# A change to a kernel

A Trainium2 kernel in raw Bass. Each change is traced through the code before it is run; then its result is given, and at the end why.

## The inputs

From the reference program:

~~~python
kernel_name = 'mk_gnn_resnorm_d4_gnn_r16_31a1ea'
~~~

The reference program's inputs, by name, type and shape:

~~~text
x: float32 [3125, 64]
src: int32 [103125]
dst: int32 [103125]
edge_attr_16: float32 [103125, 16]
edge_type_16: int32 [103125]
edge_type_4: int32 [103125]
edge_weight1: float32 [103125, 1]
L0_gnn_We: float32 [16, 64]
L0_gnn_be: float32 [64]
L0_gnn_W1: float32 [64, 64]
L0_gnn_b1: float32 [64]
L0_gnn_W2: float32 [64, 64]
L0_gnn_b2: float32 [64]
L1_gnn_We1: float32 [64, 128]
L1_gnn_as_e1: float32 [8, 16]
L1_gnn_ad_e1: float32 [8, 16]
L1_gnn_b_e1: float32 [128]
L1_gnn_bn1_g: float32 [128]
L1_gnn_bn1_b: float32 [128]
L1_gnn_We2: float32 [128, 256]
L1_gnn_as_e2: float32 [8, 32]
L1_gnn_ad_e2: float32 [8, 32]
L1_gnn_b_e2: float32 [32]
L1_gnn_Wd1: float32 [32, 128]
L1_gnn_as_d1: float32 [8, 16]
L1_gnn_ad_d1: float32 [8, 16]
L1_gnn_b_d1: float32 [128]
L1_gnn_bn2_g: float32 [128]
L1_gnn_bn2_b: float32 [128]
L1_gnn_Wd2: float32 [128, 512]
L1_gnn_as_d2: float32 [8, 64]
L1_gnn_ad_d2: float32 [8, 64]
L1_gnn_b_d2: float32 [64]
L2_gnn_W: float32 [4, 64, 64]
L2_gnn_b: float32 [4, 64]
L2_gnn_w_ih: float32 [192, 64]
L2_gnn_w_hh: float32 [192, 64]
L2_gnn_b_ih: float32 [192]
L2_gnn_b_hh: float32 [192]
L3_gnn_weight: float32 [16, 64, 64]
~~~

## The kernel

This version passes the check below. Parts that the changes do not touch are left out, as marked.

~~~python
from contextlib import ExitStack
import concourse.bass as bass
from concourse import mybir
ALU = mybir.AluOpType
ACT = mybir.ActivationFunctionType
AX = mybir.AxisListType.X
F32 = mybir.dt.float32
I32 = mybir.dt.int32
BF16 = mybir.dt.bfloat16
N, E, D = 3125, 103125, 64
NB = 25
NP = NB * 128
ACW = NP + 128
NS = 31
HALF = 50
NT = 806
NTP = 812
SP, SL = 116, 896
K = 13
# ... lines 20 to 25 left out
KG = 16
GR = [(c, min(KG, NT - c)) for c in range(0, NT, KG)]
NGR = len(GR)
SPL = 4064
class Sig:
    def __init__(self, sem, step=1):
        self.sem, self.step, self.sent, self.taken = sem, step, 0, 0
    def one(self):
        self.sent += self.step
        return self.sem, self.step
    def now(self):
        return self.sem, self.sent
# ... lines 38 to 40 left out
def build(nc, I, out):
    with ExitStack() as ctx:
# ... lines 43 to 52 left out
        ps = [ctx.enter_context(nc.psum_tensor(f"ps{i}", [128, 512], F32)) for i in range(8)]
        V, A, T = sig("dve_done"), sig("act_done"), sig("pe_done")
        t2v, t2a, a2v = sig("pe_for_dve"), sig("pe_for_act"), sig("act_for_dve")
# ... lines 56 to 58 left out
        ones = sb("ones", [1, 128])
# ... lines 60 to 65 left out
        xn = sb("xn", [128, NB, D])
        pool = sb("pool", [128, NP + 1600 + 18716])
        xT = pool[:, 0:NP]
        wl = pool[:, NP:NP + 1600]
        arena = pool[:, NP + 1600:NP + 1600 + 18716]
        ACC = sb("ACC", [128, 5 * SPL])
        acc4 = ACC[:, 0:4 * ACW].rearrange("p (i n) -> p i n", i=4)
        acc = acc4[:, 0, :]
# ... lines 74 to 83 left out
        onec = sb("onec", [128, 1])
# ... lines 85 to 87 left out
        node = sb("node", [128, NB], I32)
# ... lines 89 to 91 left out
        fpair = aux[:, 50:100].rearrange("p (b k) -> p b k", k=2)
# ... lines 93 to 101 left out
        cnt_d = dram("cnt_d", (NS << 21, 1), BF16)
        cnt4 = cnt_d.rearrange("(b p j c) o -> b p (j c o)", b=NS, p=128, c=128)
        key_d = dram("key_d", (SP, SL))
        flag_d = dram("flag_d", (4096, 2))
        cidx = arena[:, 17500:17500 + NT].bitcast(I32)
        cmul = arena[:, 10816:10816 + NT]
        cval = arena[:, 18306:18306 + 403].bitcast(BF16)
# ... lines 109 to 117 left out
        filled, flag0, flagged, counted = dsig("cnt_filled"), dsig("flag_zeroed"), dsig("flagged"), dsig("counted")
        counted_ready = sig("counts_ready")
# ... lines 120 to 123 left out
        mark = {}
# ... lines 125 to 143 left out
        def vector_carry(ends, back):
# ... lines 145 to 153 left out
            if back:
                v.tensor_tensor_scan(out=rv(cr[:, 0:SP - 1]), data0=rv(frow[0:1, 1, 1:SP]), data1=rv(er[:, 1:SP]),
                                     initial=0.0, op0=ALU.mult, op1=ALU.add).then_inc(*V.one())
            else:
                v.tensor_tensor_scan(out=cr[:, 1:SP], data0=frow[0:1, 0, 0:SP - 1], data1=er[:, 0:SP - 1],
                                     initial=0.0, op0=ALU.mult, op1=ALU.add).then_inc(*V.one())
# ... lines 160 to 304 left out
        def tensor_prep():
            t.wait_ge(*const.now())
            t.wait_ge(*mark["brow"])
            for i, (lo, hi) in enumerate(HALVES):
                mm = t.matmul(ps[i][:, 0:hi - lo], ones[0:1, 0:128], brow[:, lo:hi], start=True, stop=True)
            mm.then_inc(*t2v.one())
            t.wait_ge(*mark["cb"])
            for k in range(2):
                mm = t.transpose(ps[2][0:8, SP * k:SP * (k + 1)], cb[:, 8 * k:8 * k + 8], ident[0:SP, 0:SP])
# ... lines 314 to 321 left out
            for c0, m in ((0, 4), (4, 3)):
                for c in range(c0, c0 + m):
                    mm = t.transpose(ps[c0 // 4][:, SP * (c - c0):SP * (c - c0) + SP],
# ... lines 325 to 335 left out
        def sync_prep():
            s.dma_start(srcT[:, :], I["srcT"][:, :]).then_inc(*lists.one())
            s.dma_start(dstT[:, :], I["dstT"][:, :]).then_inc(*lists.one())
            s.dma_start(cst[:, :], I["cst"][:, :]).then_inc(*lists.one())
            s.dma_start(dst0[:, :], I["dst0"][:, :]).then_inc(*lists.one())
            s.dma_start(dstS, I["dstS"][:, :]).then_inc(*lists.one())
            s.dma_start(xn[:, :, :], I["x"].rearrange("(b p) f -> p b f", p=128)).then_inc(*lists.one())
            s.dma_start(xT[0:D, :], I["xT"][:, :]).then_inc(*lists.one())
            s.dma_start(srcS, I["srcS"][:, :]).then_inc(*srcs_in.one())
            s.dma_start(endT[:, :].bitcast(I32), I["dstN"][:, :]).then_inc(*next_in.one())
# ... lines 346 to 354 left out
        def vector_windows(gi):
            s0 = gi * K // 4 * 4
# ... lines 357 to 361 left out
        def vector_add_windows(gi, FA, o, added):
            regs = vector_windows(gi)
            for c, (k0, m) in enumerate(CHUNKS):
                bk = (NC_ * gi + c) % 6
                v.wait_ge(o["mm"].sem, NC_ * gi + c + 1)
                for i in range(m):
# ... lines 368 to 371 left out
                    add = v.tensor_tensor(out=win, in0=win, in1=ps[bk][0:FA, 128 * i:128 * i + 128], op=ALU.add)
                    add.then_inc(*(added.one() if i == m - 1 else V.one()))
        def gpsimd_gather(table, idx, gb, arrived, o):
            for gi in range(NG):
                b = gi % 2
                if gi >= 2:
                    g.wait_ge(o["mm"].sem, NC_ * (gi - 1))
                for k in range(K):
                    c = gi * K + k
                    g.indirect_dma_start(
                        out=gb[b][:, k, :], out_offset=None, in_=table,
                        in_offset=bass.IndirectOffsetOnAxis(ap=idx[:, c:c + 1], axis=0)).then_inc(*arrived[b].one())
        def vector_onehot(gi, oh, o):
            b = gi % 2
            if gi >= 2:
                v.wait_ge(o["mm"].sem, NC_ * (gi - 1))
# ... lines 388 to 390 left out
        def tensor_products(gi, msg, oh, FA, o, added):
            b = gi % 2
            for c, (k0, m) in enumerate(CHUNKS):
# ... lines 394 to 396 left out
                for i in range(m):
                    mm = t.matmul(ps[u % 6][0:FA, 128 * i:128 * i + 128], msg[:, k0 + i, :], oh[b][:, k0 + i, :],
                                  start=True, stop=True)
                mm.then_inc(*o["mm"].one())
# ... lines 401 to 409 left out
        def vector_layernorm():
# ... lines 411 to 415 left out
            v.tensor_reduce(out=mu, in_=xn[:, :, :], axis=AX, op=ALU.add).then_inc(*V.one())
# ... lines 417 to 419 left out
            v.tensor_tensor(out=xn[:, :, :], in0=xn[:, :, :], in1=br(mu), op=ALU.subtract).then_inc(*V.one())
            v.wait_ge(*V.now())
            v.tensor_tensor(out=sq, in0=xn[:, :, :], in1=xn[:, :, :], op=ALU.mult).then_inc(*V.one())
            v.wait_ge(*V.now())
            v.tensor_reduce(out=var, in_=sq, axis=AX, op=ALU.add).then_inc(*V.one())
# ... lines 425 to 430 left out
            v.tensor_tensor(out=xn[:, :, :], in0=xn[:, :, :], in1=br(rs), op=ALU.mult).then_inc(*V.one())
# ... lines 432 to 435 left out
        def vector_to_T():
            for j, b0 in enumerate(range(0, NB, 4)):
                nb = min(4, NB - b0)
                v.wait_ge(*t2v.next())
                v.tensor_copy(xT[0:D, 128 * b0:128 * (b0 + nb)], ps[j % 4][0:D, 0:128 * nb]).then_inc(*V.one())
                mark["toT", j] = V.now()
        def tensor_to_T():
            t.wait_ge(*mark["normed"])
            for j, b0 in enumerate(range(0, NB, 4)):
                nb = min(4, NB - b0)
                if j >= 4:
                    t.wait_ge(*mark["toT", j - 4])
                for b in range(b0, b0 + nb):
                    mm = t.transpose(ps[j % 4][0:D, 128 * (b - b0):128 * (b - b0) + 128], xn[:, b, :], ident[:, :])
                mm.then_inc(*t2v.one())
        def vector_add_transposed():
            for j, b0 in enumerate(range(0, NB, 8)):
                nb = min(8, NB - b0)
                v.wait_ge(*t2v.next())
                v.tensor_tensor(out=xn[:, b0:b0 + nb, :], in0=xn[:, b0:b0 + nb, :],
                                in1=ps[j % 4][:, 0:D * nb].rearrange("p (b f) -> p b f", f=D),
                                op=ALU.add).then_inc(*V.one())
        def tensor_add_transposed(src):
            for j, b0 in enumerate(range(0, NB, 8)):
                nb = min(8, NB - b0)
                for b in range(b0, b0 + nb):
                    mm = t.transpose(ps[j % 4][:, D * (b - b0):D * (b - b0) + D], src[0:D, 128 * b:128 * b + 128],
                                     ident[0:D, 0:D])
                mm.then_inc(*t2v.one())
        def norm_and_transpose():
            vector_layernorm()
            vector_to_T()
# ... lines 468 to 474 stand in the diff
        eam = sig("l0_edge_mm")
        o_m = 2 * K * 64 + 2 * K * 128
# ... lines 477 to 483 stand in the diff
            v.wait_ge(*V.now())
            v.wait_ge(*key_out.now())
            for j in range(2):
# ... lines 487 to 492 stand in the diff
                v.wait_ge(eam.sem, gi + 1)
                v.wait_ge(arrived_l0[b].sem, 16 * K * (gi // 2 + 1))
                if gi >= 2:
# ... lines 496 to 503 left out
                if gi < NGR:
                    vector_segments(gi)
                if gi:
                    vector_add_windows(gi - 1, 65, o_l0, added_l0)
            vector_add_windows(NG - 1, 65, o_l0, added_l0)
        def scalar_l0():
            a.wait_ge(*mark["l0_ready"])
            for gi in range(NG):
                b = gi % 2
                if gi >= 2:
                    a.wait_ge(o_l0["mm"].sem, NC_ * (gi - 1))
                a.wait_ge(*mark["l0_pre", gi])
                a.activation(mb[b][:, :, 0:64], gb0[b], ACT.Relu).then_inc(*o_l0["msg"].one())
        def tensor_l0():
            t.wait_ge(*w0.now())
            for gi in range(NG):
# ... lines 520 to 523 left out
                for k in range(K):
                    mm = t.matmul(ps[6 + k // 8][:, 64 * (k % 8):64 * (k % 8) + 64], ea[b][:, 128 * k:128 * k + 128],
                                  We, start=True, stop=True)
                mm.then_inc(*eam.one())
# ... lines 528 to 540 stand in the diff
                b = gi % 2
                if gi >= 2:
                    s.wait_ge(eam.sem, gi - 1)
                s.dma_start(ea[b], I["eaT"][:, gi * K * 128:(gi + 1) * K * 128]).then_inc(*ea_in[b].one())
                sync_multiplicity(gi)
                sync_segments(gi)
        def gpsimd_l0():
# ... lines 548 to 553 stand in the diff
        tensor_l0()
        gpsimd_l0()
        L = "L1_gnn_"
        gat_w = dsig("gat_w")
        def sync_weights(kin, C, W_in, as_in, ad_in):
            HC = 8 * C
            s.dma_start(wl[0:kin, 0:HC], W_in[:, :]).then_inc(*gat_w.one())
            for o, x in ((512, as_in), (1024, ad_in)):
# ... lines 562 to 570 stand in the diff
            mark["cum"] = V.now()
            v.wait_ge(*t2v.next())
            v.tensor_copy(start[:, :], ps[7][:, 0:NB]).then_inc(*V.one())
            mark["cum_copied"] = V.now()
            v.wait_ge(*V.now())
            v.tensor_scalar(first2[:, :], start[:, :], 7, None, ALU.logical_shift_right).then_inc(*V.one())
            v.tensor_copy(cval, cmul).then_inc(*counted_ready.one())
            v.wait_ge(*V.now())
            v.tensor_tensor(out=node[:, :], in0=node[:, :], in1=first2[:, :], op=ALU.add).then_inc(*V.one())
            v.wait_ge(*V.now())
            v.tensor_scalar(low[:, :], start[:, :], 127, None, ALU.bitwise_and).then_inc(*V.one())
            v.memset(fpair[:, :, 0:1], 1.0).then_inc(*V.one())
            v.wait_ge(*V.now())
            v.tensor_scalar(fpair[:, :, 1], low[:, :], 0.0, None, ALU.is_equal).then_inc(*V.one())
            v.scalar_tensor_tensor(out=start[:, :], in0=low[:, :], scalar=float(NTP), in1=first2[:, :], op0=ALU.mult,
                                   op1=ALU.add).then_inc(*V.one())
            mark["fslot"] = mark["start"] = V.now()
            for j, b0 in enumerate(range(0, NB, 8)):
                nb = min(8, NB - b0)
                v.wait_ge(*t2v.next())
                v.tensor_tensor(out=xn[:, b0:b0 + nb, :], in0=xn[:, b0:b0 + nb, :],
# ... lines 592 to 594 left out
        def scalar_l0_end():
            for i, (c, w) in enumerate(CHP):
                a.wait_ge(*t2a.next())
# ... lines 598 to 623 stand in the diff
        s.wait_ge(*mark["mlp", 3])
        sync_weights(64, 16, I[L + "We1"], I[L + "as_e1"], I[L + "ad_e1"])
        barrier()
        packed, eT, mxT = sig("gat_packed"), sig("gat_eT"), sig("gat_maxT")
        logit, prob, wready = sig("gat_logit"), sig("gat_prob"), sig("gat_weighted")
# ... lines 629 to 635 left out
        flag_in, slot_out = dsig("flag_in"), dsig("slot_out")
        scale_mm, scaled, turned, turn_out = sig("gat_scale_mm"), sig("gat_scaled"), sig("gat_turned"), sig("gat_turn_out")
        slot_hot, slot_mm, slot_add = sig("gat_slot_hot"), sig("gat_slot_mm"), sig("gat_slot_add")
# ... lines 639 to 659 stand in the diff
            s.dma_start(frs, flag_d[0:SPL, 0:1].rearrange("s o -> o s")).then_inc(*flag_in.one())
            s.dma_start(grs, flag_d[0:SPL, 1:2].rearrange("s o -> o s")).then_inc(*flag_in.one())
        def sync_slot_rows(gi):
# ... lines 663 to 669 left out
        def vector_slot_map(gi):
            if gi == 3:
                v.wait_ge(flag_in.sem, 32)
                v.tensor_tensor_scan(out=nrow, data0=onec[0:1, 0:1].to_broadcast([1, SPL]), data1=frs, initial=-1.0,
# ... lines 674 to 677 left out
            elif gi == 7:
                v.wait_ge(*V.now())
                v.tensor_copy(winS[:, 0:NS], nrow[:, 0:SW].rearrange("o (b c) -> o b c", c=128)[:, :, 0]).then_inc(*V.one())
# ... lines 681 to 686 left out
        def vector_slot_nodes():
            v.wait_ge(*t2v.next())
            v.tensor_copy(relS[:, 0:NS], ps[7][:, 0:NS]).then_inc(*V.one())
            v.wait_ge(*V.now())
            v.tensor_tensor(out=relS[:, 0:NS], in0=relS[:, 0:NS], in1=ps[6][:, 0:NS], op=ALU.subtract).then_inc(*V.one())
            v.wait_ge(*V.now())
        def tensor_slot_nodes():
            t.wait_ge(*tile_out.now())
            for b in range(NS):
                t.matmul(ps[7][:, b:b + 1], nrow[:, 128 * b:128 * b + 128], onec[0:1, 0:1], start=True, stop=True)
# ... lines 697 to 703 stand in the diff
            HC = 8 * C
            RW = HC + 8
            M, NPL, MX = PLANES[C]
            RS = M * NPL
# ... lines 708 to 713 stand in the diff
            dtb = dram(name + "_d", (NP, 8))
            hb = arena[:, 0:NB * RW].rearrange("p (b f) -> p b f", f=RW)
            pr = arena[0:kin, NB * RW:NB * RW + HC]
            wa = arena[0:kin, NB * RW + HC:NB * RW + HC + 16]
            CB = 512 // HC
            chunks = [(b0, min(CB, NB - b0)) for b0 in range(0, NB, CB)]
            sco = ps[4][:, 0:16 * NB].rearrange("p (b k) -> p b k", k=16)
            ini = small[:, 96:152].rearrange("p (j h) -> p j h", h=8)
            iniT = small[:, 152:208]
# ... lines 723 to 728 stand in the diff
                x.sent for x in (scale_mm, scaled, turned, turn_out, slot_hot, slot_mm, slot_add))
            g0 = [x.sent for x in gat_g]
            l0 = [x.sent for x in lists_g]
# ... lines 732 to 734 left out
            def sync_table():
                if layer == 0:
# ... lines 737 to 740 left out
                for b0, n in STORES:
                    for i, (c0, m) in enumerate(chunks):
                        if c0 < b0 + n and c0 + m > b0:
                            s.wait_ge(*mark["row_h", i])
                    s.dma_start(ht[128 * b0:128 * (b0 + n), :].rearrange("(b p) f -> p b f", p=128),
                                hb[:, b0:b0 + n, :]).then_inc(*tab.one())
# ... lines 747 to 750 left out
            def vector_table():
                v.wait_ge(*weights)
                v.wait_ge(*V.now())
                for k, vec in ((0, av), (1, dv)):
# ... lines 755 to 757 left out
                    v.tensor_reduce(out=wa[:, 8 * k:8 * k + 8], in_=pr.rearrange("p (h c) -> p h c", h=8),
                                    axis=AX, op=ALU.add).then_inc(*V.one())
                mark["wa"] = V.now()
                v.wait_ge(*t2v.next())
# ... lines 762 to 765 left out
                for i, (b0, n) in enumerate(chunks):
                    if i % 2:
                        v.wait_ge(*t2v.next())
# ... lines 769 to 774 left out
                if RS > RW + 8:
                    v.memset(gbr[:, :, RW:RS], 0.0).then_inc(*V.one())
                v.wait_ge(*t2v.next())
                v.tensor_copy(iniT, ps[4][:, 448:504]).then_inc(*V.one())
                v.wait_ge(*V.now())
            def scalar_table():
                for i, (b0, n) in enumerate(chunks):
                    if i % 2 == 0:
                        a.wait_ge(*t2a.next())
                        a.activation(hb[:, b0:b0 + n, 8:RW],
# ... lines 785 to 787 left out
            def tensor_table():
                t.wait_ge(*weights)
                t.wait_ge(*mark["wa"])
                for b in range(NB):
                    mm = t.matmul(ps[4][:, 16 * b:16 * b + 16], xT[0:kin, 128 * b:128 * b + 128], wa,
                                  start=True, stop=True)
                mm.then_inc(*t2v.one())
                for i, (b0, n) in enumerate(chunks):
                    if i >= 7:
                        t.wait_ge(*mark["row_h", i - 7])
                    for b in range(b0, b0 + n):
                        mm = t.matmul(ps[BK[i % 7]][:, HC * (b - b0):HC * (b - b0 + 1)], xT[0:kin, 128 * b:128 * b + 128],
                                      w, start=True, stop=True)
                    mm.then_inc(*(t2v if i % 2 else t2a).one())
                for i in range(max(len(chunks) - 7, 0), len(chunks)):
                    t.wait_ge(*mark["row_h", i])
                t.wait_ge(*mark["row_s"])
# ... lines 805 to 812 stand in the diff
                for b in range(NB):
                    if b == 8:
                        g.wait_ge(gat_d.sem, d0_ + 16)
                        for j in range(7):
                            g.indirect_dma_start(out=ini[:, j, :], out_offset=None, in_=dtb,
                                                 in_offset=bass.IndirectOffsetOnAxis(ap=dst0[:, j:j + 1], axis=0)
                                                 ).then_inc(*ini_in.one())
                    rows = min(128, N + 1 - 128 * b)
                    g.indirect_dma_start(
                        out=edge_d, out_offset=bass.IndirectOffsetOnAxis(ap=start[0:rows, b:b + 1], axis=0),
                        in_=sdn[0:rows, b, :], in_offset=None).then_inc(*gat_sc.one())
            RT = 32 if C == 64 else 48
            OHT = 24 if C == 64 else 32
# ... lines 826 to 857 left out
            def vector_edge_logits(gi):
# ... lines 859 to 863 left out
                v.tensor_tensor_scan(out=e, data0=sg[:, 0:128], data1=ps[7][0:r, 128:256], initial=iniT[0:r, gi:gi + 1],
# ... lines 865 to 870 left out
                v.tensor_tensor_scan(out=fw[0:r, :], data0=sg[:, 0:128], data1=e, initial=-BIG, op0=ALU.add,
                                     op1=ALU.max).then_inc(*V.one())
                v.wait_ge(*V.now())
                v.tensor_tensor_scan(out=rv(ml[0:r, :]), data0=rv(sg[:, 1:129]), data1=rv(fw[0:r, :]), initial=-BIG,
# ... lines 875 to 877 left out
            def vector_edge_weights(gi):
                b, (c, n) = gi % 2, GR[gi]
                rows = gbr[:, c % RT:c % RT + n, :]
                v.wait_ge(mxT.sem, mx0 + gi + 1)
                v.tensor_tensor(out=rows[:, :, 0:8], in0=ps[6][:, 0:8 * n].rearrange("p (k h) -> p k h", h=8),
                                in1=wsT[:, c:c + n].unsqueeze(2).to_broadcast([128, n, 8]), op=ALU.mult).then_inc(*V.one())
                v.tensor_tensor(out=rows[:, :, mxc:mxc + 8],
                                in0=ps[6][:, 128:128 + 8 * n].rearrange("p (k h) -> p k h", h=8),
                                in1=endT[:, c:c + n].unsqueeze(2).to_broadcast([128, n, 8]), op=ALU.mult).then_inc(*V.one())
# ... lines 887 to 895 stand in the diff
                vector_edge_onehot(*hs[0])
                vector_edge_logits(gi)
                if len(hs) > 1:
                    vector_edge_onehot(*hs[1])
            def vector_pass():
                vector_edge_prepare(0)
                for gi in range(NGR):
                    vector_edge_weights(gi)
                    if gi + 1 < NGR:
                        vector_edge_prepare(gi + 1)
                    if layer == 0:
# ... lines 907 to 912 left out
            def planes(tile):
                st, k = tile // S, tile % S
                if C == 16:
                    return [ps[2 * (st % R) + k // 2][0:M, 256 * (k % 2):256 * (k % 2) + 256]]
                if C == 32:
                    return [ps[2 * (st % R) + k][0:M, 0:384]]
                return [ps[2 * (st % R) + k][0:M, 0:512], ps[4 + st % R][0:M, 128 * k:128 * k + 128]]
            def scalar_slots(tile, reg):
# ... lines 921 to 929 left out
                if C == 64:
                    a.activation(win[:, 0:4, bass.ds(reg, 128)], pl[0].rearrange("p (i c) -> p i c", c=128),
                                 ACT.Copy).then_inc(*A.one())
                    a.activation(win[:, 4, bass.ds(reg, 128)], pl[1], ACT.Copy).then_inc(*(tile_out if last else A).one())
                else:
                    a.activation(win[:, 0:NPL, bass.ds(reg, 128)], pl[0].rearrange("p (i c) -> p i c", c=128),
                                 ACT.Copy).then_inc(*(tile_out if last else A).one())
            def scalar_pass():
                a.wait_ge(*mark["sums_zero"])
                scalar_exp(0)
                for gi in range(NGR):
                    c, n = GR[gi]
                    _, regs = nc.values_load_multi_w_load_instructions(
                        dstT[0:1, c:c + n], engines=[mybir.EngineType.Activation], min_val=0, max_val=N,
# ... lines 944 to 950 stand in the diff
                t.wait_ge(lists_g[b].sem, l0[b] + 32 * (gi // 2 + 1))
                t.transpose(ps[7][0:8 * n, 128:256], sdl[:, b, 0:8 * n], ident[:, :])
                t.wait_ge(packed.sem, pk0 + gi + 1)
                t.transpose(ps[7][0:8 * n, 0:128], sc[:, b, 0:8 * n], ident[:, :]).then_inc(*eT.one())
# ... lines 955 to 961 left out
            def tensor_tile(tile):
                if tile % 8 == 0:
                    t.wait_ge(wready.sem, wr0 + half_no[tile] + 1)
# ... lines 965 to 968 left out
                for i in range(NPL):
                    o = pl[i // 4][:, 128 * (i % 4):128 * (i % 4) + 128]
                    mm = t.matmul(o, gbr[:, tile % RT, M * i:M * i + M], oh, start=True, stop=True)
                if tile % S == S - 1 or tile == NT - 1:
                    mm.then_inc(*tile_mm.one())
            def tensor_pass():
                tensor_turn_scores(0)
# ... lines 976 to 986 stand in the diff
                for gi in range(NGR):
                    c0, n = GR[gi]
                    for c in range(c0, c0 + n):
                        if c >= RT and c % S == 0:
                            g.wait_ge(tile_mm.sem, tm0 + set_of(c - RT))
                        g.indirect_dma_start(
# ... lines 993 to 1004 stand in the diff
                if layer == 0:
                    for x in fseg_out:
                        s.wait_ge(*x.now())
                for gi in range(NGR):
# ... lines 1009 to 1013 left out
                    if layer == 0:
# ... lines 1015 to 1031 left out
            def sync_slots():
                s.wait_ge(*tile_mm.now())
                s.wait_ge(*wready.now())
                s.wait_ge(*slot_out.now())
                for j, o in ((1, negS), (0, conS), (2, lastS)):
                    s.dma_start(o, slot_d[j, 0:o.shape[1]].partition_broadcast(8)).then_inc(*slots_in.one())
                if dst is not None:
                    s.dma_start(small[0:C, 0:1], dst[1].unsqueeze(1)).then_inc(*gat_b.one())
                else:
                    for j, x in enumerate(bn):
                        s.dma_start(small[:, j:j + 1], x.unsqueeze(1)).then_inc(*bn_in.one())
# ... lines 1043 to 1080 left out
            def vector_merge():
# ... lines 1082 to 1084 left out
                for j in range(len(CHS) + 1):
# ... lines 1086 to 1092 left out
                    for b in blocks(j - 1):
                        if b >= 2:
                            v.wait_ge(slot_mm.sem, smm0 + b - 1)
# ... lines 1096 to 1101 left out
            def vector_slot_add(b):
# ... lines 1103 to 1107 left out
                v.wait_ge(slot_mm.sem, smm0 + b + 1)
# ... lines 1109 to 1112 left out
            def scalar_merge():
                for b in range(NS):
                    a.wait_ge(turned.sem, tn0 + b + 1)
                    if b >= 2:
                        a.wait_ge(slot_mm.sem, smm0 + b - 1)
                    a.activation(ybuf[b % 2][:, 0:nout], ps[3 + b % 2][:, 0:nout], ACT.Copy).then_inc(*turn_out.one())
            def tensor_node(b):
# ... lines 1120 to 1123 left out
                t.matmul(ps[5 + b % 2][0:nout, 0:128], ybuf[b % 2][:, 0:nout], shot[b % 2], start=True,
                         stop=True).then_inc(*slot_mm.one())
            def tensor_merge_slots():
# ... lines 1127 to 1129 left out
                for j in range(len(CHS) + 1):
                    if j < len(CHS):
                        c, w_ = CHS[j]
                        for i in range(NPL):
# ... lines 1134 to 1136 left out
                            t.matmul(ps[n % 3][0:M, 0:w_], hx[C][:, M * p:M * p + M], den[:, c:c + w_], start=True,
                                     stop=True).then_inc(*scale_mm.one())
                    for b in blocks(j - 1):
# ... lines 1140 to 1142 left out
                        for i in range(NPL):
                            mm = t.matmul(ps[3 + b % 2][:, 0:nout], A5[0:M, i, 128 * b:128 * b + 128],
                                          sel[C][0:M, nout * i:nout * i + nout], start=(i == 0), stop=(i == NPL - 1))
                        mm.then_inc(*turned.one())
                        if b:
                            tensor_node(b - 1)
                tensor_node(NS - 1)
            def vector_mean():
                if dst is not None:
                    v.wait_ge(gat_b.sem, b0_ + 16)
                    v.wait_ge(*slot_add.now())
                    v.tensor_scalar(dst[0][0:C, 0:NP], nsum[0:C, 0:NP], 0.125, small[0:C, 0:1], ALU.mult,
                                    ALU.add).then_inc(*V.one())
            vector_slots()
            sync_slots()
            scalar_shares()
# ... lines 1159 to 1164 stand in the diff
            barrier()
        def batchnorm():
            p = small[:, 0:8]
            part = small[:, 16:41]
            x = nsum[:, 0:N]
            o = xT[:, 0:N]
            def vector_bn():
# ... lines 1172 to 1174 left out
                v.tensor_reduce(out=part, in_=x.rearrange("p (b n) -> p b n", b=25), axis=AX,
                                op=ALU.add).then_inc(*V.one())
                v.wait_ge(*V.now())
                v.tensor_reduce(out=p[:, 3:4], in_=part, axis=AX, op=ALU.add).then_inc(*V.one())
# ... lines 1179 to 1185 left out
                v.tensor_reduce(out=part, in_=o.rearrange("p (b n) -> p b n", b=25), axis=AX,
                                op=ALU.add).then_inc(*V.one())
                v.wait_ge(*V.now())
                v.tensor_reduce(out=p[:, 4:5], in_=part, axis=AX, op=ALU.add).then_inc(*V.one())
# ... lines 1190 to 1196 left out
                v.memset(xT[:, N:NP], 0.0).then_inc(*V.one())
# ... lines 1198 to 1219 left out
        for dst_, src_ in ((ew, "ewT"), (idx16, "et16T")):
            s.dma_start(dst_, I[src_][:, :]).then_inc(*idx_in.one())
# ... lines 1222 to 1224 left out
        r_, z_, n_ = (gates[:, 512 * j:512 * (j + 1)].rearrange("p (a c) -> p a c", a=2) for j in range(3))
# ... lines 1226 to 1233 left out
        NR = len(ring)
        cnt_in = [dsig(f"cnt{j}_in") for j in range(NR)]
        half_mm, y_sum, merge_mm, win_add = sig("half_mm"), sig("slot_sum"), sig("merge_mm"), sig("window_add")
        def sync_l2_prep():
            s.dma_start(wc[0:D, :], I["L2_W"][:, :]).then_inc(*w2.one())
            s.dma_start(wc[D:D + 1, :], I["L2_gnn_b"].rearrange("t e -> (t e)").unsqueeze(0)).then_inc(*w2.one())
            s.dma_start(wih, I["L2_wih"][:, :]).then_inc(*w2.one())
            s.dma_start(whh, I["L2_whh"][:, :]).then_inc(*w2.one())
            s.dma_start(bih, I["L2_bih"][:, :]).then_inc(*w2.one())
            s.dma_start(bhh, I["L2_bhh"][:, :]).then_inc(*w2.one())
        def vector_l2_prep():
# ... lines 1245 to 1248 left out
            v.memset(xT[D:D + 1, :], 1.0).then_inc(*V.one())
# ... lines 1250 to 1259 left out
        def vector_block(b, width, per, base):
            hb, j = block_buffers(width), b % 4
            for i, c in enumerate(range(0, width, 512)):
                if (b + i) % 2:
                    v.wait_ge(*t2v.next())
# ... lines 1265 to 1279 left out
        def tensor_block(b, wts, kin, width, per):
            for i, c in enumerate(range(0, width, 512)):
# ... lines 1282 to 1285 left out
                t.matmul(ps[bank_of(b, i, per)][:, 0:w], xT[0:kin, 128 * b:128 * b + 128], wts[:, c:c + w], start=True,
                         stop=True).then_inc(*(t2v if (b + i) % 2 else t2a).one())
# ... lines 1288 to 1324 left out
        def tensor_gate(i):
# ... lines 1326 to 1331 left out
            for q, o in ((0, prz[0:D, 0:w]), (1, prz[0:D, 256:256 + w])):
                t.matmul(o, wih[:, 64 * q:64 * q + 64], x, start=True, stop=False)
                mm = t.matmul(o, whh[:, 64 * q:64 * q + 64], h, start=False, stop=True)
# ... lines 1335 to 1426 left out
        def tensor_counts(stp):
            t.wait_ge(row_low.sem, NB * (stp + 1))
            for b in range(NS):
                if b >= 2:
                    t.wait_ge(y_sum.sem, NS * stp + b - 1)
                for h in range(2):
                    u = 2 * (NS * stp + b) + h
                    t.wait_ge(cnt_in[u % NR].sem, 16 * (u // NR + 1))
                    for i in range(HALF):
                        j = HALF * h + i
                        mm = t.matmul(ps[b % 2][:, 0:192], ring[u % NR][:, i, :],
                                      table[:, j % NB, j // NB, :, :].rearrange("p k f -> p (k f)"),
                                      start=(j == 0), stop=(j == 2 * HALF - 1))
                    mm.then_inc(*half_mm.one())
# ... lines 1441 to 1443 left out
        def vector_window(stp, b, reg):
            v.wait_ge(merge_mm.sem, NS * stp + b + 1)
# ... lines 1446 to 1449 left out
        def vector_counts(stp):
            v.memset(acc[0:D, :], 0.0).then_inc(*V.one())
            v.wait_ge(*V.now())
            for b in range(NS + 1):
                if b < NS:
                    if b >= 2:
                        v.wait_ge(merge_mm.sem, NS * stp + b - 1)
                    v.tensor_tensor(out=hot[b % 2], in0=iota[:, :], in1=relS[:, b:b + 1].to_broadcast([128, 128]),
                                    op=ALU.is_equal).then_inc(*V.one())
                    v.wait_ge(half_mm.sem, 2 * (NS * stp + b + 1))
                    v.tensor_reduce(out=ysum[b % 2], in_=ps[b % 2][:, 0:192].rearrange("p (k f) -> p f k", k=3),
                                    axis=AX, op=ALU.add).then_inc(*y_sum.one())
# ... lines 1462 to 1529 left out
        s.dma_start(w3, I["L3_W"][:, :]).then_inc(*w3_in.one())
# ... lines 1531 to 1535 left out
        v.tensor_scalar(acc[0:D, 0:NP], acc[0:D, 0:NP], 0.0, None, ALU.max).then_inc(*V.one())
# ... lines 1537 to 1544 left out
        s.dma_start(out[0:24 * 128, :].rearrange("(b p) f -> p b f", p=128), xn[:, 0:24, :]).then_inc(*stored.one())
        s.dma_start(out[24 * 128:N, :], xn[0:N - 24 * 128, 24, :]).then_inc(*stored.one())
        s.wait_ge(*stored.now())
def kernel(**inputs):
# ... lines 1549 to 1556 left out
    def lay_t(v, fill=0):
        return pad(v, NT * 128, fill).reshape(NT, 128).T
    arr["srcT"] = lay_t(a["src"])
    dpad = np.concatenate([np.full(1, -1, a["dst"].dtype), pad(a["dst"], NGR * KG * 128 + 1, N)])
    rows = np.stack([dpad[t * 128:t * 128 + 130] for t in range(NGR * KG)])
    arr["dstR"] = np.repeat(rows.reshape(NGR, KG, 1, 130), 8, axis=2).reshape(NGR, 8 * KG, 130)
    nxt = rows[:NT, 2:].copy()
    nxt[:, 127] = -1
# ... lines 1565 to 1571 stand in the diff
    arr["cst"] = cst
    arr["dstT"] = lay_t(a["dst"], N)
    arr["et4S"] = pad(a["edge_type_4"], SP * SL).reshape(SP, SL)
# ... lines 1575 to 1580 left out
    arr["x"] = pad(a["x"], NP)
    arr["xT"] = arr["x"].T
    ea = pad(a["edge_attr_16"], NT * 128).T
    arr["eaT"] = np.concatenate([ea, np.ones((1, NT * 128), ea.dtype)])
# ... lines 1585 to 1600 left out
~~~

## The check

Each version is built for the chip and then run in the instruction-level simulator with its race detector on. The run must end, and the outputs must be finite and agree with the reference within bounds. A version can fail by a data race, a semaphore race, a deadlock, NaN or inf, wrong values, a read of memory that it has not written, or a refusal by the build. The simulator fills memory that was never written with NaN and refuses most reads of bytes that still belong to an earlier tile.

## Change 1, to the kernel above

~~~diff
--- before.py
+++ after.py
@@ -468,7 +468,7 @@
             scalar_layernorm()
             tensor_to_T()
         We, W1, W2 = wl[0:17, 0:64], wl[0:64, 64:128], wl[0:64, 128:192]
-        b1, b2 = wl[0:64, 192:193], wl[0:1, 200:264]
+        b1, b2 = wl[0:64, 192:193], wl[:, 200:264]
         w0 = dsig("w0_in")
         ea_in = [dsig("ea0_in"), dsig("ea1_in")]
         pre = sig("l0_pre")
@@ -477,7 +477,7 @@
         mb = [arena[:, o_m + j * K * 65:o_m + (j + 1) * K * 65].rearrange("p (k f) -> p k f", f=65) for j in range(2)]
         o_e = o_m + 2 * K * 65
         ea = [arena[0:17, o_e + j * K * 128:o_e + (j + 1) * K * 128] for j in range(2)]
-        deg, cum, onz = acc[64:65, 0:NP], xT[64:65, :], arena[64:65, 0:NP]
+        deg, cum, one64 = acc[64:65, 0:NP], xT[64:65, :], onec[64:65, 0:1]
         gb0, oh0 = pass_buffers(64)
         o_l0, added_l0, arrived_l0 = pass_signals("l0")
         def vector_l0():
@@ -487,6 +487,9 @@
                 v.memset(mb[j][:, :, 64:65], 1.0).then_inc(*V.one())
                 v.memset(fseg[j][:, 128:129], 0.0).then_inc(*V.one())
             mark["l0_ready"] = V.now()
+            v.wait_ge(*w0.now())
+            v.tensor_tensor(out=xn[:, :, :], in0=xn[:, :, :], in1=b2.unsqueeze(1).to_broadcast([128, NB, D]),
+                            op=ALU.add).then_inc(*V.one())
             for gi in range(NG):
                 b = gi % 2
                 vector_onehot(gi, oh0, o_l0)
@@ -528,13 +531,14 @@
                 t.wait_ge(o_l0["oh"].sem, gi + 1)
                 t.wait_ge(o_l0["msg"].sem, gi + 1)
                 tensor_products(gi, mb[b], oh0, 65, o_l0, added_l0)
-        def sync_l0():
+        def sync_w0():
             s.dma_start(We[0:16, :], I["L0_gnn_We"][:, :]).then_inc(*w0.one())
             s.dma_start(We[16:17, :], I["L0_gnn_be"].unsqueeze(0)).then_inc(*w0.one())
             s.dma_start(W1, I["L0_gnn_W1"][:, :]).then_inc(*w0.one())
             s.dma_start(W2, I["L0_gnn_W2"][:, :]).then_inc(*w0.one())
             s.dma_start(b1, I["L0_gnn_b1"].unsqueeze(1)).then_inc(*w0.one())
-            s.dma_start(b2, I["L0_gnn_b2"].unsqueeze(0)).then_inc(*w0.one())
+            s.dma_start(b2, I["L0_gnn_b2"].partition_broadcast(128)).then_inc(*w0.one())
+        def sync_l0():
             s.wait_ge(*mark["l0_ready"])
             s.wait_ge(*zeroed.now())
             for gi in range(NG):
@@ -548,6 +552,7 @@
             g.wait_ge(*lists.now())
             g.wait_ge(*mark["l0_ready"])
             gpsimd_gather(I["x"], srcT, gb0, arrived_l0, o_l0)
+        sync_w0()
         vector_l0()
         scalar_l0()
         sync_l0()
@@ -562,9 +567,7 @@
                 s.dma_start(wl[:, o:o + HC], x.rearrange("h c -> (h c)").partition_broadcast(128)).then_inc(*gat_w.one())
         def vector_l0_end():
             v.wait_ge(*added_l0.now())
-            v.memset(onz, 1.0).then_inc(*V.one())
-            v.wait_ge(*V.now())
-            v.tensor_tensor_scan(out=cum, data0=onz, data1=deg, initial=0.0, op0=ALU.mult,
+            v.tensor_tensor_scan(out=cum, data0=one64.to_broadcast([1, NP]), data1=deg, initial=0.0, op0=ALU.mult,
                                  op1=ALU.add).then_inc(*V.one())
             v.wait_ge(*V.now())
             v.tensor_tensor(out=cum, in0=cum, in1=deg, op=ALU.subtract).then_inc(*V.one())
@@ -598,26 +601,42 @@
                 a.activation(xT[0:D, c:c + w], ps[i % 2][0:D, 0:w], ACT.Gelu, bias=b1).then_inc(*A.one())
                 mark["gelu", i] = A.now()
         def tensor_l0_end():
-            t.wait_ge(*mark["cum"])
-            for b in range(NB):
-                mm = t.matmul(ps[7][:, b:b + 1], cum[:, 128 * b:128 * b + 128], onz[:, 0:1], start=True, stop=True)
-            mm.then_inc(*t2v.one())
-            t.wait_ge(*mark["cum_copied"])
+            t.wait_ge(*added_l0.now())
             for i, (c, w) in enumerate(CHP):
                 if i >= 2:
                     t.wait_ge(*mark["gelu", i - 2])
                 t.matmul(ps[i % 2][0:D, 0:w], W1, acc[0:D, c:c + w], start=True, stop=True).then_inc(*t2a.one())
+            t.wait_ge(*mark["cum"])
+            for b in range(NB):
+                mm = t.matmul(ps[7][:, b:b + 1], cum[:, 128 * b:128 * b + 128], one64, start=True, stop=True)
+            mm.then_inc(*t2v.one())
             t.wait_ge(*mark["gelu", len(CHP) - 1])
             for j, b0 in enumerate(range(0, NB, 8)):
                 nb = min(8, NB - b0)
                 if j >= 2:
                     t.wait_ge(*mark["mlp", j - 2])
                 for b in range(b0, b0 + nb):
-                    o = ps[2 + j % 2][:, D * (b - b0):D * (b - b0) + D]
-                    t.matmul(o, xT[0:D, 128 * b:128 * b + 128], W2, start=True, stop=False)
-                    mm = t.matmul(o, ones[0:1, 0:128], b2, start=False, stop=True)
+                    mm = t.matmul(ps[2 + j % 2][:, D * (b - b0):D * (b - b0) + D], xT[0:D, 128 * b:128 * b + 128], W2,
+                                  start=True, stop=True)
                 mm.then_inc(*t2v.one())
+        EARLY, BESIDE, MERGED, LATE = 25, 48, NS, 24
+        def scatter_counts(c0, c1):
+            for c in range(c0, c1):
+                g.indirect_dma_start(
+                    out=cnt_d, out_offset=bass.IndirectOffsetOnAxis(ap=cidx[:, c:c + 1], axis=0),
+                    in_=cval[:, c:c + 1], in_offset=None).then_inc(*counted.one())
+        def gpsimd_flags():
+            g.wait_ge(*flag0.now())
+            g.wait_ge(*mark["fslot"])
+            for b in range(NB):
+                g.indirect_dma_start(
+                    out=flag_d, out_offset=bass.IndirectOffsetOnAxis(ap=node[:, b:b + 1], axis=0),
+                    in_=fpair[:, b, :], in_offset=None).then_inc(*flagged.one())
+            g.wait_ge(*counted_ready.now())
+            g.wait_ge(*filled.now())
+            scatter_counts(0, EARLY)
         vector_l0_end()
+        gpsimd_flags()
         scalar_l0_end()
         tensor_l0_end()
         norm_and_transpose()
@@ -639,21 +658,7 @@
         A5 = ACC[:, :].rearrange("p (i n) -> p i n", i=5)
         CHS = [(c, min(512, SW - c)) for c in range(0, SW, 512)]
         nsum = pool[:, 16300:16300 + ACW]
-        def scatter_counts(c0, c1):
-            for c in range(c0, c1):
-                g.indirect_dma_start(
-                    out=cnt_d, out_offset=bass.IndirectOffsetOnAxis(ap=cidx[:, c:c + 1], axis=0),
-                    in_=cval[:, c:c + 1], in_offset=None).then_inc(*counted.one())
         frs, grs, nrow = (ACC[0:1, SPL * j:SPL * (j + 1)] for j in (2, 3, 4))
-        def gpsimd_flags():
-            g.wait_ge(*flag0.now())
-            g.wait_ge(*mark["fslot"])
-            for b in range(NB):
-                g.indirect_dma_start(
-                    out=flag_d, out_offset=bass.IndirectOffsetOnAxis(ap=node[:, b:b + 1], axis=0),
-                    in_=fpair[:, b, :], in_offset=None).then_inc(*flagged.one())
-            g.wait_ge(*counted_ready.now())
-            g.wait_ge(*filled.now())
         def sync_slot_map():
             s.wait_ge(flagged.sem, 16 * NB)
             s.wait_ge(*zeroed.now())
@@ -697,7 +702,7 @@
             mm = t.matmul(ps[6][:, 0:NS], ones[0:1, 0:128], nrow[:, 0:SW].rearrange("o (b c) -> o b c", c=128)[:, :, 0],
                           start=True, stop=True)
             mm.then_inc(*t2v.one())
-        PLANES = {16: (72, 2, 64), 32: (100, 3, 64), 64: (112, 5, 96)}
+        PLANES = {16: (72, 2, 64), 32: (100, 3, 64), 64: (106, 5, 96)}
         BK = (0, 1, 2, 3, 5, 6, 7)
         STORES = ((0, 8), (8, 8), (16, 8), (24, 1))
         def gat(name, kin, C, dst, following, bn):
@@ -708,6 +713,8 @@
             mxc = M * (NPL - 1) + MX
             nout = 128 if dst is None else C
             S, R = {16: (4, 3), 32: (2, 3), 64: (2, 2)}[C]
+            PIECE = 128 // C
+            TURN, BACK, EXP = (7, 15, 11) if C == 64 else (-1, 11, 7)
             w = wl[0:kin, 0:HC]
             av, dv = wl[:, 512:512 + HC], wl[:, 1024:1024 + HC]
             ht = dram(name + "_h", (NP, RW))
@@ -723,6 +730,7 @@
             ini_d = dram(name + "_ini", (896, 8))
             sdt_d = edge_d.rearrange("(e q) h -> e (q h)", e=128)
             layer = "abcd".index(name)
+            p0, p1 = EARLY + (BESIDE + MERGED) * layer, NT - BESIDE - MERGED - LATE
             tm0, to0, tq0 = tile_mm.sent, tile_oh.sent, tile_out.sent
             pk0, et0, mx0, lg0, pb0, wr0 = (x.sent for x in (packed, eT, mxT, logit, prob, wready))
             sc_0, sd_0, tn0, to_0, hot0, smm0, sad0 = (
@@ -805,8 +813,6 @@
                 t.wait_ge(ini_back.sem, ib0 + 16)
                 t.transpose(ps[4][:, 448:504], fw[0:56, :], ident[0:56, 0:56]).then_inc(*t2v.one())
             def gpsimd_table():
-                if layer == 0:
-                    gpsimd_flags()
                 g.wait_ge(*mark["scores"])
                 g.wait_ge(*mark["start"])
                 g.wait_ge(*zeroed.now())
@@ -887,9 +893,12 @@
                 v.wait_ge(*V.now())
                 for c1, m in halves(gi):
                     j = c1 - c
-                    gv = rows[:, j:j + m, 8:RW].rearrange("p k (h c) -> p k h c", h=8)
-                    v.tensor_tensor(out=gv, in0=gv, in1=rows[:, j:j + m, 0:8].unsqueeze(3).to_broadcast([128, m, 8, C]),
-                                    op=ALU.mult).then_inc(*wready.one())
+                    for q in range(j, j + m, PIECE):
+                        n_ = min(PIECE, j + m - q)
+                        gv = rows[:, q:q + n_, 8:RW].rearrange("p k (h c) -> p k h c", h=8)
+                        v.tensor_tensor(out=gv, in0=gv,
+                                        in1=rows[:, q:q + n_, 0:8].unsqueeze(3).to_broadcast([128, n_, 8, C]),
+                                        op=ALU.mult).then_inc(*(wready if q + n_ == j + m else V).one())
             def vector_edge_prepare(gi):
                 hs = halves(gi)
                 vector_edge_scores(gi)
@@ -944,7 +953,7 @@
                         skip_runtime_bounds_check_because="dstT is clamped to 0..N when it is loaded")
                     for k in range(n):
                         scalar_slots(c + k, regs[k])
-                        if k == 7 and gi + 1 < NGR:
+                        if k == min(EXP, n - 1) and gi + 1 < NGR:
                             scalar_exp(gi + 1)
             def tensor_turn_scores(gi):
                 b, (c, n) = gi % 2, GR[gi]
@@ -976,11 +985,13 @@
                 tensor_turn_back(0)
                 for gi in range(NGR):
                     c, n = GR[gi]
-                    if gi + 1 < NGR:
+                    if TURN < 0 and gi + 1 < NGR:
                         tensor_turn_scores(gi + 1)
                     for k in range(n):
                         tensor_tile(c + k)
-                        if k == 11 and gi + 1 < NGR:
+                        if k == TURN and gi + 1 < NGR:
+                            tensor_turn_scores(gi + 1)
+                        if k == BACK and gi + 1 < NGR:
                             tensor_turn_back(gi + 1)
             def gpsimd_pass():
                 g.wait_ge(*tab.now())
@@ -993,12 +1004,17 @@
                             out=gbr[:, c % RT, 0:RW], out_offset=None, in_=ht,
                             in_offset=bass.IndirectOffsetOnAxis(ap=srcT[:, c:c + 1], axis=0)).then_inc(*gat_g[gi % 3].one())
                         if layer == 3:
-                            scatter_counts(180 + 566 * c // NT, 180 + 566 * (c + 1) // NT)
+                            scatter_counts(p0 + (p1 - p0) * c // NT, p0 + (p1 - p0) * (c + 1) // NT)
                 g.wait_ge(*tile_out.now())
-                if layer < 3:
-                    scatter_counts(60 * layer, 60 * layer + 60)
-                else:
-                    scatter_counts(746, NT)
+                s0 = p0 if layer < 3 else p1
+                scatter_counts(s0, s0 + BESIDE)
+            def gpsimd_merge():
+                s0 = (p0 if layer < 3 else p1) + BESIDE
+                for b in range(NS):
+                    g.wait_ge(slot_mm.sem, smm0 + b + 1)
+                    scatter_counts(s0 + b, s0 + b + 1)
+                if layer == 3:
+                    scatter_counts(s0 + NS, NT)
             def sync_pass():
                 s.wait_ge(gat_sc.sem, sc0 + 16 * NB)
                 s.wait_ge(*tab.now())
@@ -1159,6 +1175,7 @@
             vector_merge()
             scalar_merge()
             tensor_merge_slots()
+            gpsimd_merge()
             vector_mean()
             for e in (v, a, t, g, s):
                 e.wait_ge(*slot_add.now())
@@ -1565,7 +1582,7 @@
     arr["dstN"] = nxt.T
     arr["dst0"] = pad(dpad[1::128], 896, N)[:896].reshape(7, 128).T
     cst = np.zeros((128, 1676), np.float32)
-    for o, q, c, m, n in ((0, 1004, 16, 72, 128), (144, 1260, 32, 100, 32), (444, 1356, 64, 112, 64)):
+    for o, q, c, m, n in ((0, 1004, 16, 72, 128), (144, 1260, 32, 100, 32), (444, 1356, 64, 106, 64)):
         f = np.arange(8 * c)
         cst[f // c, o + 8 + f] = 1
         cst[(8 + f) % m, q + n * ((8 + f) // m) + f % n] = 1
~~~

### Trace

1. Hunks in order.
- `b2` becomes `wl[:, 200:264]`, on 128 partitions.
- `onz` (arena row 64) is replaced by `one64 = onec[64:65, 0:1]`.
- `vector_l0` waits on `w0` and adds `b2` into `xn`.
- The weight DMAs move into `sync_w0()`, emitted before `vector_l0()`.
- The ones memset and its wait go; the scan's data0 becomes a broadcast.
- `tensor_l0_end` runs the W1 products first, then the `cum` products (`ps[7]`). The `cum_copied` wait and the b2 matmul go.
- `scatter_counts` and `gpsimd_flags` move before the barrier, with 25 early scatters.
- `PLANES[64]` has M 106 instead of 112, and the `cst` selectors follow.
- New `PIECE`, `TURN`, `BACK`, `EXP`, `p0`, `p1`.
- `gpsimd_table` loses the flags.
- The weight multiply is split into pieces.
- The exp, turn and turn-back points move.
- Scatters are redivided, with a new `gpsimd_merge` waiting on `slot_mm`.

2. Is `w0.now()` in `vector_l0` the full count? `sync_w0()` is emitted first and issues six DMAs, so the value is 96 if each step is 16. The Trainium skill says only the full count of a DMA means its data landed, and waiting for the sum of all six is that case. In `wl`, W2 ends at 192, b1 is 192:193 and b2 is 200:264, so they are disjoint. `sync_l0` opened with these same DMAs, and `vector_l0` and `scalar_l0` add nothing visible to the sync queue, so the issue point is unchanged. Only the partitions above 0 are new. Whether a preparation buffer lies there is left out.

3. Is the `xn` add equivalent? Before, `ps[2 + j % 2]` held W2 product + b2 and was added to `xn`. Now b2 enters `xn` first. The gather reads `I["x"]` and the W1 products read `acc`, so no printed line reads `xn` between. The later add on the same engine follows many `V.now()` waits. `b2.unsqueeze(1).to_broadcast([128, NB, D])` gives 128 x 25 x 64, both inputs starting at partition 0. This closes apart from rounding.

4. Are `one64`'s operands legal? The scan has data0 at partition 64, `deg` at 64 and `cum` at 64: one quadrant. `nrow` is already scanned with `onec[0:1, 0:1].to_broadcast`. The matmul has lhsT `cum[:, 128*b:...]` and rhs `one64`, both K=1 at partition 64. The memset of `onec`, declared [128, 1], is left out; nothing printed limits it to row 0.

5. With the memset's `V.now()` wait gone, are all adds into `acc` covered? `add.then_inc(*(added.one() if i == m - 1 else V.one()))` puts `added` only on a chunk's last add. The Trainium skill's VectorE queue is strict FIFO, but issue order alone does not prove visibility. The last add itself is waited on through `added_l0.now()`. Earlier adds precede it in one DVE stream whose next operation starts only after the pipe drains, or is at least a whole `[65,128]` operation behind. Windows may also overlap, so each add must be ordered against the previous; those lines (368-371) are left out. The finding is that the wait is thin but sufficient if the adds complete in order.

6. `tensor_l0_end`: does W1 run too early?
- `t.wait_ge(*added_l0.now())` covers the last reads of `ps[0..5]` and the writes of `acc`.
- Gelu writes `xT[0:D]` while the vector engine writes `xT[64:65]`: disjoint partitions.
- Product i waits for gelu i-2 on `ps[i % 2]`, and the scalar side waits only on `t2a`, so there is no cycle with `cum`.
- The `t2v` order is unchanged: `cum`, then the MLP groups.

Did the `cum_copied` wait guard something? It kept `ps[7]` from being overwritten. The next writer of `ps[7]` is in `tensor_table`, beyond `barrier()`, and `norm_and_transpose` uses `ps[0..3]`. Closed.

7. Early flags and scatters.
- `mark["fslot"]` is set in `vector_l0_end()`, which is emitted before `gpsimd_flags()`.
- `node` and `fpair` are written before that mark.
- `cval` signals `counted_ready`.
- Where `filled`, `flag0` and `cidx` are produced is left out. Their `now()` is right only if the issuing calls come earlier. The name `filled` beside `zeroed`, which `sync_l0` already waits for, does not settle it.
- `cidx` and `cval` (arena 17500:18306 and 18306:18709) survive layers a to d in the old schedule too, since scatters ran in every layer.

8. Are all 806 columns scattered once?
- Early: 0..24.
- Layer 0: p0=25, beside 25..72, merge 73..103.
- Layer 1: p0=104, 104..151, 152..182.
- Layer 2: p0=183, 183..230, 231..261.
- Layer 3: p0=262 and p1=806-48-31-24=703. The pass gives 262..702, beside 703..750, merge 751..781, and `scatter_counts(782, 806)`.

No gap or overlap; the total stays 806 increments of `counted`.

9. `gpsimd_merge` waits `smm0 + b + 1`. `tensor_node` increments `slot_mm` once per block, 31 per layer, and b=30 is met by `tensor_node(NS - 1)`. Nothing visible in the merge waits on gpsimd before that, so there is no cycle.

10. M=106.
- RW=520, RS=530, `mxc`=424+96=520, so maxima fill 520:528 and `RS > RW + 8` (530 > 528) still zeroes 520:530.
- Plane 4 is 424:530: 96 values, 8 maxima, 2 zeros.
- Selector: (8+511)//106=4, remainder 95, below 96. Columns end at 1356+320=1676, the array width.
- Head selector: 444+530=974, below 1004, and slices `M * p` match `o + 8 + f`.
- Maxima still start at partition 96 in the slot planes.
- `gbr` shrinks.

The three constants agree.

11. Pieces: C=64 gives q=0,2,4,6. The last one (q=6, n_=2) signals `wready`, the others `V`. A last half of m=6 gives 2,2,2 for C=64 and 4,2 for C=32. C=16 is one piece. `wready` counts stay one per half. As in step 5, the last multiply completes after the earlier ones in the same DVE stream. `n_` is local to the function.

12. C=64 order, group gi: can it deadlock?
- TensorE does tiles 0..7, then scores(gi+1), needing `packed` from `vector_edge_prepare(gi+1)`, which follows both weight halves of gi. The first one-hot half reuses tiles 16gi-8..16gi-1 (OHT=24), already multiplied.
- Logits(gi+1) then need `eT`, just sent. The second one-hot half reuses tiles 16gi..16gi+7, done.
- ScalarE runs exp(gi+1) after slot 11, which needs the set of tiles 10,11.
- TensorE tiles 12..15 (sets 6,7) need sets 4,5 evacuated (slots 8..11), before exp.
- Turn-back follows tile 15.

The group before last, gi=49, has n=16, so k=7, 11 and 15 all occur; gi=50 (n=6) has no successor. With C=16 or 32, TURN=-1 and the old positions hold. `ps[6]` was read by weights(gi) before its `wready`, and `ps[7]` by logits(gi) before that. No cycle and no bank conflict.

13. Weighing: no printed line gives a fault. The riskiest new access is the early scatter into `cnt_d` before the barrier; it is closed by `g.wait_ge(*counted_ready.now())` and `g.wait_ge(*filled.now())`, subject to the unseen emission place of the fill and of `cidx`. Second is W1 reading `acc` behind `added_l0`. The forecast is a pass, and if not, a data race.

Verdict before the run: it passes the check (chance of passing: 77 in 100).

### Result

The version passed the check. It also gave the right result on a Trainium2 chip.

## Why change 1 passed

A near version failed with a data race:

~~~text
RaceCondition: Single-core race (core 0)
READ(pool) without proper synchronization with prior op WRITE(pool) that updates w0_in to 96, but this READ only waited on w0_in >= 0. The prior op is SDMA packets on HWDGE queue of SP (qSPDynamicHW) engines 0,1,2,3,4,5,6,7,8,9,10,11,12,13,14,15 (#19 on engine 0).
Prior Instruction I-9876 :  SP DMACopy out=[dt.float32@pool_set+3400:[[23516, 128], [1, 64]]] in=[dt.float32@i_L0_gnn_b2_set:[[0, 128], [1, 64]]] queue=qSPDynamicHW mode=Copy oob_is_err=True cce_op=AluOpType.bypass single_packet=False ant_dge_precooked=True  update:S[w0_in]+=16
[cut]
~~~

From that version to this one:

~~~diff
--- before.py
+++ after.py
@@ -532,5 +532,5 @@
                 t.wait_ge(o_l0["msg"].sem, gi + 1)
                 tensor_products(gi, mb[b], oh0, 65, o_l0, added_l0)
-        def sync_l0():
+        def sync_w0():
             s.dma_start(We[0:16, :], I["L0_gnn_We"][:, :]).then_inc(*w0.one())
             s.dma_start(We[16:17, :], I["L0_gnn_be"].unsqueeze(0)).then_inc(*w0.one())
@@ -539,4 +539,5 @@
             s.dma_start(b1, I["L0_gnn_b1"].unsqueeze(1)).then_inc(*w0.one())
             s.dma_start(b2, I["L0_gnn_b2"].partition_broadcast(128)).then_inc(*w0.one())
+        def sync_l0():
             s.wait_ge(*mark["l0_ready"])
             s.wait_ge(*zeroed.now())
@@ -552,4 +553,5 @@
             g.wait_ge(*mark["l0_ready"])
             gpsimd_gather(I["x"], srcT, gb0, arrived_l0, o_l0)
+        sync_w0()
         vector_l0()
         scalar_l0()
~~~

The new add reads `b2` in `wl`, which the sync engine's DMA fills, so it needs a wait on the full `w0` count. `v.wait_ge(*w0.now())` supplies it only if the six DMAs have already been emitted: `now()` returns `self.sent` at the moment the Python line runs. This rule comes from the printed `Sig` code. Here `sync_w0()` precedes `vector_l0()`, so the wait is for 6 x 16 = 96. By the Trainium skill's DMA page, only the full count means the data landed.

The near version kept the six DMAs inside `sync_l0`, emitted after `vector_l0()`. The same wait line then froze at 0, and the message says so: the prior write "updates w0_in to 96, but this READ only waited on w0_in >= 0". Its destination `pool_set+3400` is `wl` column 200 (3200 + 200), 64 columns over 128 partitions with row pitch 3200 + 1600 + 18716 = 23516, which is `b2`. The read is not named in the kept text; it is likely the new `xn` add. The split had to leave `s.wait_ge(*mark["l0_ready"])` in `sync_l0`, because `vector_l0` sets that mark.

The trace in hindsight. Step 2 decided it: `sync_w0()` comes first, so the value is 96. The last step still ranked the early `cnt_d` scatter as riskiest, above this wait.

Step 5 is false where it says "next operation starts only after the pipe drains": the VectorE page says a next op that is not held starts earlier, and that the DRAIN does not make a same-engine read safe. Step 11 leans on it.

Steps 4, 5 and 7 rested on left-out lines (`onec`'s fill, the window lines, `filled` and `cidx`). The pass settles for the checker that no race or unwritten read arises there, and the correct chip result agrees for that run. The recounts in steps 8, 10 and 12 hold.

To carry over. When a change adds a wait built from a Python-time counter such as `now()`, check that every increment it must cover is emitted before that line; otherwise the wait silently freezes at a lower value.
